# A change to a kernel

A Trainium2 kernel in raw Bass for eight cores. Each change is traced through the code before it is run; then its result is given, and at the end why.

## The inputs

From the reference program:

~~~python
kernel_name = 'mk_seq_postln_d1_jaxref_1024_255f34'
def setup_inputs(seed: int = 0):
    np.random.seed(seed)
    _w = jnp.asarray
    def _L0_attn_setup():
        import jax, jax.numpy as jnp
        import numpy as np
        D_MODEL = 1024
        N_HEADS = 16
        D_HEAD = D_MODEL // N_HEADS
        BLOCK = 128
        B, T = (2, 2048)
        def _flash_attention(Q, K, V, block_size, scale):
            Bb, H, Tt, d = Q.shape
            n_blocks = Tt // block_size
            Kb = K.reshape(Bb, H, n_blocks, block_size, d).transpose(2, 0, 1, 3, 4)
            Vb = V.reshape(Bb, H, n_blocks, block_size, d).transpose(2, 0, 1, 3, 4)
            starts = jnp.arange(n_blocks) * block_size
            q_pos = jnp.arange(Tt)
            def step(carry, xs):
                m, l, acc = carry
                kb, vb, st = xs
                scores = scale * jnp.einsum('bhtd,bhsd->bhts', Q, kb)
                kv_pos = st + jnp.arange(block_size)
                future = kv_pos[None, :] > q_pos[:, None]
                scores = jnp.where(future[None, None], -jnp.inf, scores)
                m_new = jnp.maximum(m, jnp.max(scores, axis=-1, keepdims=True))
                p = jnp.exp(scores - m_new)
                corr = jnp.exp(m - m_new)
                l = corr * l + jnp.sum(p, axis=-1, keepdims=True)
                acc = corr * acc + jnp.einsum('bhts,bhsd->bhtd', p, vb)
                return ((m_new, l, acc), None)
            m0 = jnp.full((Bb, H, Tt, 1), -jnp.inf, dtype=jnp.float32)
            l0 = jnp.zeros((Bb, H, Tt, 1), dtype=jnp.float32)
            a0 = jnp.zeros((Bb, H, Tt, d), dtype=jnp.float32)
            (m, l, acc), _ = jax.lax.scan(step, (m0, l0, a0), (Kb, Vb, starts))
            return acc / jnp.maximum(l, 1e-12)
        key = jax.random.key(seed)
        ks = jax.random.split(key, 5)
        x = jax.random.normal(ks[0], (B, T, D_MODEL), dtype=jnp.float32)
        def init_w(k):
            return jax.random.normal(k, (D_MODEL, D_MODEL), dtype=jnp.float32) / np.sqrt(D_MODEL).astype(np.float32)
        return {'x': x, 'Wq': init_w(ks[1]), 'Wk': init_w(ks[2]), 'Wv': init_w(ks[3]), 'Wo': init_w(ks[4])}
    _L0_attn_in = _L0_attn_setup()
    def _L0_ffn_setup():
        import jax, jax.numpy as jnp
        import numpy as np
        DIM = 1024
        HIDDEN = 3072
        SCALE = 1.0 / 127.0
        def _dequant(w_int, dtype):
            return w_int.astype(dtype) * jnp.asarray(SCALE, dtype)
        key = jax.random.key(seed)
        k_x, k_g, k_u, k_d = jax.random.split(key, 4)
        x = jax.random.normal(k_x, (4, 2048, DIM), dtype=jnp.float32)
        w_gate = jax.random.randint(k_g, (HIDDEN, DIM), -127, 128, dtype=jnp.int32)
        w_up = jax.random.randint(k_u, (HIDDEN, DIM), -127, 128, dtype=jnp.int32)
        w_down = jax.random.randint(k_d, (DIM, HIDDEN), -127, 128, dtype=jnp.int32)
        return {'x': x, 'w_gate': w_gate, 'w_up': w_up, 'w_down': w_down}
    _L0_ffn_in = _L0_ffn_setup()
    _d = {
        "L0_attn_x": _L0_attn_in["x"],
        "L0_attn_Wq": _L0_attn_in["Wq"],
        "L0_attn_Wk": _L0_attn_in["Wk"],
        "L0_attn_Wv": _L0_attn_in["Wv"],
        "L0_attn_Wo": _L0_attn_in["Wo"],
        "L0_ffn_w_gate": _L0_ffn_in["w_gate"],
        "L0_ffn_w_up": _L0_ffn_in["w_up"],
        "L0_ffn_w_down": _L0_ffn_in["w_down"],
    }
    _x0 = _d["L0_attn_x"]
    _d["L0_attn_x"] = jax.random.normal(jax.random.fold_in(jax.random.key(seed), 1), (4, 4096, 1024), dtype=_x0.dtype)
    del _x0
    return _d
~~~

## The kernel

This version passes the check below.

~~~python
import numpy as np
import ml_dtypes
from contextlib import ExitStack
import concourse.bass as bass
import concourse.mybir as mybir
from concourse.bass_utils import run_bass_kernel_spmd
F32 = mybir.dt.float32
BF16 = mybir.dt.bfloat16
I32 = mybir.dt.int32
AF = mybir.ActivationFunctionType
AX = mybir.AxisListType
ALU = mybir.AluOpType
SBUF_BASE = 16512
FULL_CFG = dict(D=1024, NH=16, DH=64, HID=3072, T=4096, B=4,
                SCALE=0.125, QSCALE=1.0 / 127.0, EPS=1e-5)
def _own_blocks(cfg, parity):
    return [2 * j + parity for j in range(cfg["T"] // 256)]
def _key_blocks(cfg, parity):
    out = []
    for g in range(cfg["T"] // 1024):
        out += [8 * g + 2 * j + parity for j in range(4)]
        out += [8 * g + 2 * j + 1 - parity for j in range(4)]
    return out
def preload_table_set(nc, set_name):
    from concourse.hw_specs import get_activation_tables
    names = list(get_activation_tables(nc.m.arch))
    idx = names.index(set_name)
    return nc.scalar.add_instruction(mybir.InstLoadActFuncSet(
        name=nc.get_next_instruction_name(), act_func_set_id=idx, ins=[], outs=[]))
class Sem:
    def __init__(self, stack, nc, name):
        self.h = stack.enter_context(nc.semaphore(name))
        self.n = 0
    def inc(self, instr, k=1):
        instr.then_inc(self.h, k)
        self.n += k
        return self.n
def wait(engine, sem, value):
    if value > 0:
        engine.wait_ge(sem.h, value)
def bank_steps(g):
    steps = []
    for kb in range(8 * g):
        steps.append(([(kb, 0, 512, 0)], None))
    own, oth = 8 * g, 8 * g + 4
    for base, m in ((own, 0), (oth, 1)):
        steps.append(([(base, 0, 512, 0)], (m, 1)))
    for base, m in ((own, 0), (oth, 1)):
        steps.append(([(base + 1, 128, 384, 0), (base + 3, 384, 128, 384)], (m, 384)))
    steps.append(([(own + 2, 256, 256, 0), (oth + 2, 256, 256, 256)], (2, 256)))
    return steps
def build_program(cfg):
    D, NH, HID, T = cfg["D"], cfg["NH"], cfg["HID"], cfg["T"]
    NCH = D // 128
    NHC = HID // 128
    TOWN = T // 2
    NTS = T // 512
    NBANK = TOWN // 512
    NPASS = NH // 2
    NTT = TOWN // 128
    NWB = 4
    NPT = 4
    NOS = 3
    QS = cfg["QSCALE"]
    VW = 4 * 65
    EPS = float(cfg["EPS"])
    nc = bass.Bass("TRN2", target_bir_lowering=False, num_devices=1)
    pe, dve, act, pool, sp_q = nc.tensor, nc.vector, nc.scalar, nc.gpsimd, nc.sync
    xP = nc.dram_tensor("xP", [NTS, 128, NCH * 512], F32, kind="ExternalInput").ap()
    xtok = nc.dram_tensor("xtok", [TOWN, D], F32, kind="ExternalInput").ap()
    wqP = nc.dram_tensor("wqP", [NPASS, 128, NCH * 128], F32, kind="ExternalInput").ap()
    wkP = nc.dram_tensor("wkP", [NPASS, 128, NCH * 128], F32, kind="ExternalInput").ap()
    wvP = nc.dram_tensor("wvP", [NPASS // 2, 128, NCH * 256], F32, kind="ExternalInput").ap()
    woP = nc.dram_tensor("woP", [128, NCH * D], F32, kind="ExternalInput").ap()
    wguP = nc.dram_tensor("wguP", [NHC, 128, 2 * D], I32, kind="ExternalInput").ap()
    wdP = nc.dram_tensor("wdP", [128, NHC * D], I32, kind="ExternalInput").ap()
    maskd = nc.dram_tensor("maskd", [128, 3 * 512], BF16, kind="ExternalInput").ap()
    identd = nc.dram_tensor("identd", [128, 128], BF16, kind="ExternalInput").ap()
    selfd = nc.dram_tensor("selfd", [128, 4], F32, kind="ExternalInput").ap()
    yout = nc.dram_tensor("yout", [TOWN, D], F32, kind="ExternalOutput").ap()
    linvd = nc.dram_tensor("linvd", [NPASS * NBANK, 1024], F32, kind="Internal").ap()
    wgub = nc.dram_tensor("wgub", [NHC, 128, 2 * D], BF16, kind="Internal").ap()
    wdb = nc.dram_tensor("wdb", [128, NHC * D], BF16, kind="Internal").ap()
    KB = 1024
    st = ExitStack()
    with st:
        def region(offset):
            at = [SBUF_BASE + offset]
            def place(name, shape, dtype):
                size = {F32: 4, BF16: 2}[dtype]
                for n in shape[1:]:
                    size *= n
                t = nc.alloc_sbuf_tensor_at(name, shape, dtype, offset=at[0])
                at[0] += (size + 31) // 32 * 32
                return t
            return place
        A0, B0, C0 = 0, 64 * KB, 112 * KB
        D0 = C0 + 58 * KB
        F0 = D0 + 28 * KB
        at_a = region(A0)
        xb = [at_a(f"xb{i}", [128, NCH * 512], BF16) for i in range(NTS)]
        at_a = region(A0)
        x1 = [at_a(f"x1_{t}", [128, D], F32) for t in range(NTT)]
        at_b = region(B0)
        ofm = at_b("ofm", [128, NCH * TOWN], BF16)
        wkb = [at_b(f"wkb{i}", [128, NCH * 128], BF16) for i in range(2)]
        wqb = [at_b(f"wqb{i}", [128, NCH * 128], BF16) for i in range(2)]
        wvb = [at_b(f"wvb{i}", [128, NCH * 256], BF16) for i in range(2)]
        at_b = region(B0 + 32 * KB)
        wob = at_b("wob", [128, NCH * D], BF16)
        at_b = region(B0)
        wd = at_b("wd", [128, NHC * D], BF16)
        at_c = region(C0)
        kbuf = [at_c(f"kbuf{i}", [128, T], BF16) for i in range(2)]
        qbuf = [at_c(f"qbuf{i}", [128, TOWN], BF16) for i in range(2)]
        vbuf = [at_c(f"vbuf{i}", [128, 32 * VW], BF16) for i in range(2)]
        at_c = region(C0)
        x1T = [at_c(f"x1T{i}", [128, NCH * 512], BF16) for i in range(4)]
        wgu = [at_c(f"wgu{i}", [128, 2 * D], BF16) for i in range(NWB)]
        ybf = [at_c(f"ybf{i}", [128, D], BF16) for i in range(3)]
        sgb = [at_c(f"sgb{i}", [128, 512], BF16) for i in range(2)]
        at_d = region(D0)
        pt = [at_d(f"pt{i}", [128, 1024], BF16) for i in range(NPT)]
        ostg = [at_d(f"ostg{i}", [65, 1024], F32) for i in range(NOS)]
        lb = [at_d(f"lb{i}", [64, 1024], F32) for i in range(2)]
        at_d = region(D0)
        hbuf = at_d("hbuf", [128, NHC * 512], BF16)
        at_f = region(F0)
        sq = at_f("sq", [128, 2048], BF16)
        mk = at_f("mk", [128, 3 * 512], BF16)
        ident = at_f("ident", [128, 128], BF16)
        onesb = at_f("onesb", [128, 32], BF16)
        onesf = at_f("onesf", [128, 128], F32)
        self4 = at_f("self4", [128, 4], F32)
        epsc = at_f("epsc", [128, 1], F32)
        cbias = [at_f(f"cbias{i}", [128, 1], F32) for i in range(2)]
        red = at_f("red", [128, 4], F32)
        e8 = at_f("e8", [128, 8], F32)
        kq = at_f("kq", [128, 4], F32)
        lcol = [at_f(f"lcol{i}", [128, 8], F32) for i in range(4)]
        rcol = [at_f(f"rcol{i}", [128, 8], F32) for i in range(4)]
        st6 = [at_f(f"st6_{i}", [128, 12], F32) for i in range(2)]
        mv = [at_f(f"mv{t}", [128, 8], F32) for t in range(NTT)]
        s_pe = Sem(st, nc, "s_pe")
        s_dve = Sem(st, nc, "s_dve")
        s_act = Sem(st, nc, "s_act")
        s_ini = Sem(st, nc, "s_ini")
        s_xb = [Sem(st, nc, f"s_xb{i}") for i in range(NTS)]
        s_wk = [Sem(st, nc, f"s_wk{i}") for i in range(2)]
        s_wq = [Sem(st, nc, f"s_wq{i}") for i in range(2)]
        s_wv = [Sem(st, nc, f"s_wv{i}") for i in range(2)]
        s_lc = [Sem(st, nc, f"s_lc{i}") for i in range(4)]
        s_lw = [Sem(st, nc, f"s_lw{i}") for i in range(4)]
        s_lb = [Sem(st, nc, f"s_lb{i}") for i in range(2)]
        s_wo = Sem(st, nc, "s_wo")
        s_x1 = [Sem(st, nc, f"s_x1{i}") for i in range(4)]
        s_wg = [Sem(st, nc, f"s_wg{i}") for i in range(NWB)]
        s_wd = [Sem(st, nc, f"s_wd{i}") for i in range(6)]
        s_out = Sem(st, nc, "s_out")
        s_cv = Sem(st, nc, "s_cv")
        s_ini.inc(sp_q.dma_start(mk[:, :], maskd), 16)
        s_ini.inc(sp_q.dma_start(ident[:, :], identd), 16)
        s_ini.inc(sp_q.dma_start(self4[:, :], selfd), 16)
        dve.memset(onesb[:, :], 1.0)
        dve.memset(onesf[:, :], 1.0)
        dve.memset(epsc[:, :], EPS)
        for i in range(2):
            ones_at = vbuf[i][:, :].rearrange("p (k c) -> p k c", c=65)[:, :, 64:65]
            s_dve.inc(dve.memset(ones_at, 1.0))
        preset = s_dve.n
        preload_table_set(nc, "natural_log_exp_and_others")
        wk_at, wq_at, wv_at = {}, {}, {}
        def load_wk(p):
            wk_at[p] = s_wk[p % 2].inc(pool.dma_start(wkb[p % 2][:, :], wkP[p]), 16)
        def load_wq(p):
            wq_at[p] = s_wq[p % 2].inc(pool.dma_start(wqb[p % 2][:, :], wqP[p]), 16)
        def load_wv(v):
            wv_at[v] = s_wv[v % 2].inc(pool.dma_start(wvb[v % 2][:, :], wvP[v]), 16)
        def load_x(ts):
            s_xb[ts].inc(pool.dma_start(xb[ts][:, :], xP[ts]), 16)
        load_wk(0)
        load_x(0)
        load_wq(0)
        load_wv(0)
        for ts in range(1, NTS):
            load_x(ts)
        load_wk(1)
        load_wq(1)
        load_wv(1)
        att_ps = ExitStack()
        sps = [att_ps.enter_context(nc.psum_tensor(f"sps{i}", [128, 1024], F32))
               for i in range(2)]
        ops = att_ps.enter_context(nc.psum_tensor("ops", [65, 1024], F32))
        pp = [att_ps.enter_context(nc.psum_tensor(f"pp{i}", [128, 512], F32))
              for i in range(2)]
        pp_free = [0, 0]
        pp_turn = [0]
        def next_pp():
            i = pp_turn[0] % 2
            pp_turn[0] += 1
            return i
        k_ready, q_ready, v_ready, c_ready = {}, {}, {}, {}
        def k_group(p, ts):
            i = next_pp()
            wait(pe, s_dve, pp_free[i])
            wait(pe, s_wk[p % 2], wk_at[p])
            wait(pe, s_xb[ts], 16)
            for c in range(NCH):
                mm = pe.matmul(pp[i][:, :], wkb[p % 2][:, c * 128:(c + 1) * 128],
                               xb[ts][:, c * 512:(c + 1) * 512],
                               start=(c == 0), stop=(c == NCH - 1))
                if c < NCH - 1:
                    yield 1.0
            s_pe.inc(mm)
            wait(dve, s_pe, s_pe.n)
            s_dve.inc(dve.tensor_copy(kbuf[p % 2][:, ts * 512:(ts + 1) * 512], pp[i][:, :]))
            pp_free[i] = s_dve.n
            k_ready[p] = s_dve.n
            yield 1.0
        def q_group(p, g):
            i = next_pp()
            wait(pe, s_dve, pp_free[i])
            wait(pe, s_wq[p % 2], wq_at[p])
            wait(pe, s_xb[2 * g], 16)
            for c in range(NCH):
                mm = pe.matmul(pp[i][:, :], wqb[p % 2][:, c * 128:(c + 1) * 128],
                               xb[2 * g][:, c * 512:(c + 1) * 512],
                               start=(c == 0), stop=(c == NCH - 1))
                if c < NCH - 1:
                    yield 1.0
            s_pe.inc(mm)
            wait(dve, s_pe, s_pe.n)
            s_dve.inc(dve.tensor_scalar_mul(qbuf[p % 2][:, g * 512:(g + 1) * 512],
                                            pp[i][:, :], cfg["SCALE"]))
            pp_free[i] = s_dve.n
            q_ready[p] = s_dve.n
            yield 1.0
        def v_group(v, ts, half):
            i = next_pp()
            wait(pe, s_dve, pp_free[i])
            wait(pe, s_wv[v % 2], wv_at[v])
            wait(pe, s_xb[ts], 16)
            for b in range(2):
                t0 = (2 * half + b) * 128
                for c in range(NCH):
                    mm = pe.matmul(pp[i][:, b * 256:(b + 1) * 256],
                                   xb[ts][:, c * 512 + t0:c * 512 + t0 + 128],
                                   wvb[v % 2][:, c * 256:(c + 1) * 256],
                                   start=(c == 0), stop=(c == NCH - 1))
                    if b == 0 or c < NCH - 1:
                        yield 0.52
            s_pe.inc(mm)
            wait(dve, s_pe, s_pe.n)
            kb = ts * 4 + half * 2
            dst = vbuf[v % 2][:, kb * VW:(kb + 2) * VW].rearrange(
                "p (k c) -> p k c", c=65)[:, :, 0:64]
            src = pp[i][:, :].rearrange("p (k c) -> p k c", c=64)
            s_dve.inc(dve.tensor_copy(dst, src))
            pp_free[i] = s_dve.n
            v_ready[v] = s_dve.n
            yield 0.52
        sq_free = [0]
        sq_at = [0, 0]
        nrm_at = [0, 0, 0]
        act_c = [0]
        e8_free = [0]
        def squares(p, part):
            src = (kbuf[p % 2][:, 0:2048], kbuf[p % 2][:, 2048:4096], qbuf[p % 2][:, :])[part]
            wait(dve, s_dve, max(k_ready[p], q_ready.get(p, 0)))
            wait(dve, s_pe, sq_free[0])
            for h in range(2):
                s_dve.inc(dve.tensor_mul(sq[:, h * 1024:(h + 1) * 1024],
                                         src[:, h * 1024:(h + 1) * 1024],
                                         src[:, h * 1024:(h + 1) * 1024]))
            sq_at[0] = s_dve.n
        def norms(p, part):
            i = next_pp()
            wait(pe, s_dve, max(pp_free[i], sq_at[0], preset))
            for j in range(4):
                mm = pe.matmul(pp[i][32 * j:32 * j + 32, :], onesb[:, :],
                               sq[:, j * 512:(j + 1) * 512], start=True, stop=True)
            s_pe.inc(mm)
            sq_free[0] = s_pe.n
            wait(dve, s_pe, s_pe.n)
            s_dve.inc(dve.reduce_max(red[:, part:part + 1], pp[i][:, :], axis=AX.X))
            pp_free[i] = s_dve.n
            nrm_at[part] = s_dve.n
        def spread(p):
            wait(dve, s_ini, s_ini.n)
            wait(dve, s_dve, s_dve.n)
            wait(dve, s_pe, e8_free[0])
            s_dve.inc(dve.tensor_max(red[:, 0:1], red[:, 0:1], red[:, 1:2]))
            wait(dve, s_dve, s_dve.n)
            dve.tensor_scalar_mul(e8[:, 0:4], self4[:, :], red[:, 0:1])
            s_dve.inc(dve.tensor_scalar_mul(e8[:, 4:8], self4[:, :], red[:, 2:3]))
            sq_at[1] = s_dve.n
        def gather_max(p):
            i = next_pp()
            wait(pe, s_dve, max(pp_free[i], sq_at[1]))
            e8_free[0] = s_pe.inc(pe.matmul(pp[i][:, 0:8], onesf[:, :], e8[:, :],
                                            start=True, stop=True))
            wait(dve, s_pe, s_pe.n)
            wait(dve, s_act, act_c[0])
            s_dve.inc(dve.reduce_max(kq[:, 0:2], pp[i][:, 0:8].rearrange(
                "p (a b) -> p a b", a=2), axis=AX.X))
            pp_free[i] = s_dve.n
            sq_at[1] = s_dve.n
        def roots(p):
            wait(act, s_dve, sq_at[1])
            s_act.inc(act.activation(kq[:, 2:4], kq[:, 0:2], AF.Ln))
            wait(act, s_act, s_act.n)
            act_c[0] = s_act.inc(act.activation(kq[:, 0:2], kq[:, 2:4], AF.Exp, scale=0.5))
            wait(dve, s_act, s_act.n)
            c_ready[p] = s_dve.inc(dve.scalar_tensor_tensor(
                cbias[p % 2][:, 0:1], kq[:, 0:1], -1.0, kq[:, 1:2],
                op0=ALU.mult, op1=ALU.mult))
        def bound(p):
            squares(p, 0)
            yield 0.5
            norms(p, 0)
            squares(p, 1)
            yield 1.5
            norms(p, 1)
            squares(p, 2)
            yield 1.5
            norms(p, 2)
            spread(p)
            yield 1.5
            gather_max(p)
            yield 0.5
            roots(p)
            yield 0.0
        def together(groups, stages):
            for g in groups:
                yield from g
                cost = next(stages, None)
                if cost is not None:
                    yield cost
            for cost in stages:
                yield cost
        def proj_kq(p):
            for ts in range(NTS):
                yield from k_group(p, ts)
                if ts % 2 == 1:
                    yield from q_group(p, ts // 2)
            if p + 2 < NPASS:
                wait(pool, s_pe, s_pe.n)
                load_wk(p + 2)
                load_wq(p + 2)
        def filler(p):
            if p + 1 >= NPASS:
                return
            v = (p + 2) // 2
            yield from proj_kq(p + 1)
            groups = []
            if 2 * v < NPASS:
                lo = 0 if p % 2 == 0 else NTS // 2
                groups = [v_group(v, ts, h) for ts in range(lo, lo + NTS // 2) for h in range(2)]
            yield from together(groups, bound(p + 1))
            if p % 2 == 1 and v + 1 < NPASS // 2:
                wait(pool, s_pe, s_pe.n)
                load_wv(v + 1)
        def filler_cost(p):
            if p + 1 >= NPASS:
                return 0.0
            cost = 12 * 8 + 5.5
            if 2 * ((p + 2) // 2) < NPASS:
                cost += 8 * 16 * 0.52
            return cost
        for ts in range(NTS):
            for _ in k_group(0, ts):
                pass
            if ts % 2 == 0:
                for _ in q_group(0, ts // 2):
                    pass
            if ts < NTS - 1:
                for h in range(2):
                    for _ in v_group(0, ts, h):
                        pass
            if ts == NTS // 2:
                squares(0, 0)
            if ts == NTS // 2 + 1:
                norms(0, 0)
        wait(pool, s_pe, s_pe.n)
        load_wk(2)
        load_wq(2)
        work = filler(0)
        rate = [filler_cost(0) / 68.0]
        credit = [0.0]
        def fill(least):
            if credit[0] < least:
                return
            while credit[0] > 0:
                cost = next(work, None)
                if cost is None:
                    credit[0] = 0.0
                    return
                credit[0] -= cost
        def ahead(units):
            for _ in range(units):
                next(work)
        squares(0, 1)
        for _ in v_group(0, NTS - 1, 0):
            pass
        norms(0, 1)
        squares(0, 2)
        for _ in v_group(0, NTS - 1, 1):
            pass
        norms(0, 2)
        spread(0)
        ahead(8)
        gather_max(0)
        ahead(4)
        roots(0)
        plan = []
        for p in range(NPASS):
            for g in range(NBANK):
                bs = bank_steps(g)
                for n, (segs, mask) in enumerate(bs):
                    plan.append(dict(p=p, g=g, unit=p * NBANK + g, segs=segs, mask=mask,
                                     first=(n == 0), last=(n == len(bs) - 1),
                                     opens=(g == 0 and n == 0)))
        exp_at = {}
        pt_at = {}
        pv_at = {}
        evac_at = [0]
        pending = []
        wo_ready = {}
        def scores(j):
            s = plan[j]
            p, g = s["p"], s["g"]
            buf = sps[j % 2]
            kt, qt = kbuf[p % 2], qbuf[p % 2]
            if j >= 2:
                wait(pe, s_act, exp_at[j - 2])
            if s["opens"]:
                wait(pe, s_dve, max(k_ready[p], q_ready[p]))
            for kb, q0, w, so in s["segs"]:
                for h in range(2):
                    r = slice(64 * h, 64 * h + 64)
                    mm = pe.matmul(buf[:, h * 512 + so:h * 512 + so + w],
                                   kt[r, kb * 128:kb * 128 + 128],
                                   qt[r, g * 512 + q0:g * 512 + q0 + w],
                                   start=True, stop=True)
            s_pe.inc(mm)
            wait(act, s_pe, s_pe.n)
            if s["opens"]:
                wait(act, s_dve, c_ready[p])
            exp_at[j] = s_act.inc(act.activation(pt[j % NPT][:, :], buf[:, :], AF.Exp,
                                                 bias=cbias[p % 2][:, 0:1]))
            pt_at[j] = (s_act, s_act.n)
        def masks(j):
            s = plan[j]
            if s["mask"] is None:
                return
            kind, stride = s["mask"]
            wait(dve, s_act, exp_at[j])
            if j == 0:
                wait(dve, s_ini, s_ini.n)
            t = pt[j % NPT][:, :]
            m = mk[:, kind * 512:(kind + 1) * 512]
            if stride == 1:
                tv = t.rearrange("p (h q) -> p h q", h=2)[:, :, 0:128]
                mv_ = m[:, 0:256].rearrange("p (h q) -> p h q", h=2)
            else:
                tv = t.rearrange("p (h b q) -> p h b q", h=2, q=128)[:, :, 0:4:stride // 128, :]
                mv_ = m.rearrange("p (h b q) -> p h b q", h=2, q=128)
            s_dve.inc(dve.tensor_mul(tv, tv, mv_))
            pt_at[j] = (s_dve, s_dve.n)
        def values(j, half_turn, turn_of_heads):
            s = plan[j]
            p = s["p"]
            vt = vbuf[(p // 2) % 2]
            if half_turn == 0:
                wait(pe, pt_at[j][0], pt_at[j][1])
                if s["first"]:
                    wait(pe, s_dve, evac_at[0])
                if s["opens"]:
                    wait(pe, s_dve, v_ready[p // 2])
            for kb, q0, w, so in s["segs"]:
                for half in range(2):
                    h = half ^ turn_of_heads
                    r = slice(64 * half, 64 * half + 64)
                    c0 = kb * VW + (2 * (p % 2) + h) * 65
                    mm = pe.matmul(ops[:, h * 512 + q0:h * 512 + q0 + w],
                                   vt[r, c0:c0 + 65],
                                   pt[j % NPT][r, h * 512 + so:h * 512 + so + w],
                                   start=(s["first"] and half_turn == 0),
                                   stop=(s["last"] and half_turn == 1),
                                   skip_group_check=True)
            pv_at[j] = s_pe.inc(mm)
        ostg_free = [0] * NOS
        lb_free = [0, 0]
        def unit_out(u, j):
            o = ostg[u % NOS]
            wait(dve, s_pe, pv_at[j])
            wait(dve, s_dve, ostg_free[u % NOS])
            evac_at[0] = s_dve.inc(dve.tensor_copy(o[:, :], ops[:, :]))
            i = u % 4
            wait(sp_q, s_dve, s_dve.n)
            s_lc[i].inc(sp_q.dma_start(lcol[i][:, :], o[64:65, :]), 16)
        def unit_recip(u):
            i = u % 4
            wait(dve, s_lc[i], s_lc[i].n)
            wait(dve, s_lw[i], s_lw[i].n)
            s_dve.inc(dve.reciprocal(rcol[i][:, :], lcol[i][:, :]))
            wait(sp_q, s_dve, s_dve.n)
            s_lw[i].inc(sp_q.dma_start(
                linvd[u:u + 1, :].rearrange("o (p f) -> (o p) f", f=8), rcol[i][:, :]), 16)
            wait(sp_q, s_lw[i], s_lw[i].n)
            k = u % 2
            wait(sp_q, s_dve, lb_free[k])
            s_lb[k].inc(sp_q.dma_start(
                lb[k][:, :], linvd[u:u + 1, :].partition_broadcast(64)), 16)
        def unit_scale(u):
            k = u % 2
            p, g = u // NBANK, u % NBANK
            o = ostg[u % NOS]
            wait(dve, s_lb[k], s_lb[k].n)
            for h in range(2):
                s_dve.inc(dve.tensor_mul(
                    ofm[64 * h:64 * h + 64, p * TOWN + g * 512:p * TOWN + g * 512 + 512],
                    o[0:64, h * 512:(h + 1) * 512], lb[k][:, h * 512:(h + 1) * 512]))
            ostg_free[u % NOS] = s_dve.n
            lb_free[k] = s_dve.n
            wo_ready[u] = s_dve.n
        def settle(now):
            while pending and pending[0][0] <= now:
                pending.pop(0)[1]()
        pieces = [(wgub[n], wguP[n]) for n in range(NHC)]
        pieces += [(wdb[:, n * 2 * D:(n + 1) * 2 * D], wdP[:, n * 2 * D:(n + 1) * 2 * D])
                   for n in range(NHC // 2)]
        def convert_piece():
            if pieces:
                to, of = pieces.pop(0)
                wait(pool, s_pe, s_pe.n)
                s_cv.inc(pool.dma_start(to, of), 16)
        def wo_load(n):
            s_wo.inc(pool.dma_start(wob[:, n * 2 * D:(n + 1) * 2 * D],
                                    woP[:, n * 2 * D:(n + 1) * 2 * D]), 16)
        def x1_load(t):
            s_x1[t // 4].inc(pool.dma_start(x1[t][:, :], xtok[t * 128:(t + 1) * 128, :]), 16)
        def look_ahead(j):
            nonlocal work
            if j >= NJ:
                return
            s = plan[j]
            if s["opens"] and j > 0:
                for _ in work:
                    pass
                p = s["p"]
                work = filler(p)
                rate[0] = filler_cost(p) / 67.0
                credit[0] = 0.0
            scores(j)
        def finished(j):
            done = plan[j]
            if done["last"]:
                u = done["unit"]
                unit_out(u, j)
                pending.append((j + 6, lambda u=u: unit_recip(u)))
                pending.append((j + 16, lambda u=u: unit_scale(u)))
                pending.sort(key=lambda e: e[0])
            if done["p"] < NPASS - 1:
                if j % 13 == 12:
                    convert_piece()
            else:
                n = j - (NJ - 68)
                if n < 8 and n % 2 == 0:
                    wait(pool, s_pe, s_pe.n)
                    wo_load(n // 2)
                elif n >= 8 and n % 3 == 0 and n // 3 - 3 < NTT:
                    wait(pool, s_pe, s_pe.n)
                    x1_load(n // 3 - 3)
        NJ = len(plan)
        periods = []
        for j in range(NJ):
            if periods and len(periods[-1]) == 1 and plan[periods[-1][0]]["unit"] == plan[j]["unit"]:
                periods[-1].append(j)
            else:
                periods.append([j])
        periods.append([])
        AT_END = 7.5
        scores(0)
        scores(1)
        before = []
        for n, now in enumerate(periods):
            heads = n % 2
            if before:
                wait(pe, s_pe, pv_at[before[-1]])
            for j in before:
                values(j, 1, heads)
                finished(j)
            if now and plan[now[0]]["first"]:
                steps = len(bank_steps(plan[now[0]]["g"]))
                share = max(0.0, rate[0] * steps - AT_END) / ((steps + 1) // 2)
            for j in now:
                look_ahead(j + 2)
                masks(j)
                if plan[j]["first"] and j > 0:
                    credit[0] += AT_END
                    fill(0.1)
                values(j, 0, heads)
                settle(j)
            credit[0] += share
            fill(1.0)
            before = now
        att_pe = s_pe.n
        att_act = s_act.n
        att_dve = s_dve.n
        att_ps.close()
        dps = [[st.enter_context(nc.psum_tensor(f"dps{i}_{h}", [128, 512], F32))
                for h in range(2)] for i in range(2)]
        ups = [st.enter_context(nc.psum_tensor(f"ups{i}", [128, 512], F32)) for i in range(2)]
        gps = st.enter_context(nc.psum_tensor("gps", [128, 512], F32))
        tps = st.enter_context(nc.psum_tensor("tps", [128, 1024], BF16))
        dps_free = [[(s_act, att_act)] * 2, [(s_act, att_act)] * 2]
        tps_free = [(s_dve, att_dve)]
        ybf_free = [att_pe] * 3
        ybf_at = {}
        x1T_at = {}
        def moments(t, h, ready):
            xv = x1[t][:, h * 512:(h + 1) * 512]
            wait(dve, s_dve, ready)
            s_dve.inc(dve.bn_stats(st6[t % 2][:, 6 * h:6 * h + 6], xv))
        def mean_var(t):
            m = mv[t]
            wait(dve, s_dve, s_dve.n)
            s_dve.inc(dve.bn_aggr(m[:, 0:2], st6[t % 2][:, :]))
            wait(dve, s_dve, s_dve.n)
            return s_dve.inc(dve.tensor_scalar_mul(m[:, 4:5], m[:, 0:1], -1.0))
        def rstd_shift(t, ready):
            m = mv[t]
            wait(act, s_dve, ready)
            s_act.inc(act.activation(m[:, 5:6], m[:, 1:2], AF.Ln, bias=epsc[:, 0:1]))
            wait(act, s_act, s_act.n)
            s_act.inc(act.activation(m[:, 2:3], m[:, 5:6], AF.Exp, scale=-0.5))
            wait(act, s_act, s_act.n)
            s_act.inc(act.activation(m[:, 3:4], m[:, 4:5], AF.Identity, scale=m[:, 2:3]))
            wait(act, s_act, s_act.n)
        def out_proj(t):
            g, i = t // 4, t % 2
            if t % 4 == 0:
                wait(pe, s_dve, max(wo_ready[p * NBANK + g] for p in range(NPASS)))
                if t == 0:
                    wait(pe, s_wo, s_wo.n)
            for h in range(2):
                wait(pe, dps_free[i][h][0], dps_free[i][h][1])
                for kc in range(NCH):
                    mm = pe.matmul(dps[i][h][:, :],
                                   ofm[:, kc * TOWN + t * 128:kc * TOWN + t * 128 + 128],
                                   wob[:, kc * D + h * 512:kc * D + h * 512 + 512],
                                   start=(kc == 0), stop=(kc == NCH - 1))
                s_pe.inc(mm)
                wait(dve, s_pe, s_pe.n)
                if h == 0:
                    wait(dve, s_x1[t // 4], s_x1[t // 4].n)
                xv = x1[t][:, h * 512:(h + 1) * 512]
                s_dve.inc(dve.tensor_add(xv, dps[i][h][:, :], xv))
                dps_free[i][h] = (s_dve, s_dve.n)
                moments(t, h, s_dve.n)
            ready = mean_var(t)
            rstd_shift(t, ready)
            wait(act, s_pe, ybf_free[t % 3])
            ybf_at[t] = s_act.inc(act.activation(ybf[t % 3][:, :], x1[t][:, :], AF.Identity,
                                                 bias=mv[t][:, 3:4], scale=mv[t][:, 2:3]))
        def turn(t):
            g, k = t // 4, t % 4
            wait(pe, s_act, ybf_at[t])
            wait(pe, tps_free[0][0], tps_free[0][1])
            for c in range(NCH):
                mm = pe.transpose(tps[:, c * 128:(c + 1) * 128],
                                  ybf[t % 3][:, c * 128:(c + 1) * 128], ident[:, :])
            ybf_free[t % 3] = s_pe.inc(mm)
            wait(act, s_pe, s_pe.n)
            dst = x1T[g][:, :].rearrange("p (c q) -> p c q", c=NCH)[:, :, k * 128:(k + 1) * 128]
            src = tps[:, :].rearrange("p (c q) -> p c q", c=NCH)
            x1T_at[g] = s_act.inc(act.copy(dst, src))
            tps_free[0] = (s_act, s_act.n)
        wgu_free = [att_pe] * NWB
        wgu_at = {}
        wgu_next = [0]
        def load_wgu():
            n = wgu_next[0]
            if n >= NBANK * NHC:
                return
            i = n % NWB
            wait(pool, s_pe, wgu_free[i])
            wgu_at[n] = s_wg[i].inc(pool.dma_start(wgu[i][:, :], wgub[n % NHC]), 16)
            wgu_next[0] += 1
        wd_next = [0]
        def load_wd():
            n = wd_next[0]
            if n < 6:
                s_wd[n].inc(pool.dma_start(wd[:, n * 4 * D:(n + 1) * 4 * D],
                                           wdb[:, n * 4 * D:(n + 1) * 4 * D]), 16)
                wd_next[0] += 1
        wait(pool, s_cv, s_cv.n)
        for _ in range(NWB):
            load_wgu()
        LAG = 2
        for t in range(NTT + LAG):
            if t == 2:
                settle(NJ + 100)
                ofm_done = s_dve.n
            if t >= LAG:
                turn(t - LAG)
            if t < NTT:
                out_proj(t)
            if t == NTT - 1:
                wait(pool, s_pe, s_pe.n)
        gps_free = [0]
        ups_free = [0, 0]
        sgb_free = [0, 0]
        h_at = {}
        h_free = [0]
        def gate_up(g):
            xt = x1T[g]
            wait(pe, s_act, x1T_at[g])
            for hc in range(NHC):
                n = g * NHC + hc
                i = n % NWB
                j = hc % 2
                wait(pe, s_wg[i], wgu_at[n])
                wait(pe, s_act, gps_free[0])
                if n == 0:
                    wait(pe, s_dve, max(pp_free))
                for c in range(NCH):
                    mm = pe.matmul(gps[:, :], wgu[i][:, c * 128:(c + 1) * 128],
                                   xt[:, c * 512:(c + 1) * 512],
                                   start=(c == 0), stop=(c == NCH - 1))
                g_done = s_pe.inc(mm)
                wait(pe, s_dve, ups_free[j])
                for c in range(NCH):
                    mm = pe.matmul(ups[j][:, :], wgu[i][:, D + c * 128:D + (c + 1) * 128],
                                   xt[:, c * 512:(c + 1) * 512],
                                   start=(c == 0), stop=(c == NCH - 1))
                wgu_free[i] = s_pe.inc(mm)
                wait(act, s_pe, g_done)
                wait(act, s_dve, sgb_free[j])
                gps_free[0] = s_act.inc(act.activation(sgb[j][:, :], gps[:, :], AF.Silu, scale=QS))
                wait(dve, s_pe, max(wgu_free[i], h_free[0]))
                wait(dve, s_act, s_act.n)
                h_at[hc] = s_dve.inc(dve.scalar_tensor_tensor(
                    hbuf[:, hc * 512:(hc + 1) * 512], ups[j][:, :], QS * QS, sgb[j][:, :],
                    op0=ALU.mult, op1=ALU.mult))
                ups_free[j] = s_dve.n
                sgb_free[j] = s_dve.n
                load_wgu()
                if hc % 2 == 0:
                    load_wd()
        ln2_ready = {}
        def finish_tile(t):
            rstd_shift(t, ln2_ready[t])
            if t == NTT - 1:
                both = s_act.n
                s_act.inc(act.activation(x1[t][:, 0:512], x1[t][:, 0:512], AF.Identity,
                                         bias=mv[t][:, 3:4], scale=mv[t][:, 2:3]))
                wait(sp_q, s_act, s_act.n)
                s_out.inc(sp_q.dma_start(yout[t * 128:(t + 1) * 128, 0:512],
                                         x1[t][:, 0:512]), 16)
                wait(dve, s_act, both)
                s_dve.inc(dve.tensor_scalar(x1[t][:, 512:D], x1[t][:, 512:D], mv[t][:, 2:3],
                                            mv[t][:, 3:4], ALU.mult, ALU.add))
                wait(sp_q, s_dve, s_dve.n)
                s_out.inc(sp_q.dma_start(yout[t * 128:(t + 1) * 128, 512:D],
                                         x1[t][:, 512:D]), 16)
                return
            s_act.inc(act.activation(x1[t][:, :], x1[t][:, :], AF.Identity,
                                     bias=mv[t][:, 3:4], scale=mv[t][:, 2:3]))
            wait(sp_q, s_act, s_act.n)
            s_out.inc(sp_q.dma_start(yout[t * 128:(t + 1) * 128, :], x1[t][:, :]), 16)
        def down(g):
            preload_table_set(nc, "natural_log_exp_and_others")
            for k in range(4):
                t = 4 * g + k
                i = t % 2
                for h in range(2):
                    wait(pe, dps_free[i][h][0], dps_free[i][h][1])
                    for hc in range(NHC):
                        if k == 0 and h == 0:
                            wait(pe, s_dve, h_at[hc])
                            if g == 0 and hc % 4 == 0:
                                wait(pe, s_wd[hc // 4], 16)
                        mm = pe.matmul(dps[i][h][:, :],
                                       hbuf[:, hc * 512 + k * 128:hc * 512 + k * 128 + 128],
                                       wd[:, hc * D + h * 512:hc * D + h * 512 + 512],
                                       start=(hc == 0), stop=(hc == NHC - 1))
                    s_pe.inc(mm)
                    wait(dve, s_pe, s_pe.n)
                    xv = x1[t][:, h * 512:(h + 1) * 512]
                    wait(dve, s_act, ybf_at[t])
                    s_dve.inc(dve.scalar_tensor_tensor(xv, xv, mv[t][:, 2:3], dps[i][h][:, :],
                                                       op0=ALU.mult, op1=ALU.add))
                    dps_free[i][h] = (s_dve, s_dve.n)
                    moments(t, h, s_dve.n)
                ln2_ready[t] = mean_var(t)
                if g > 0:
                    finish_tile(t - 4)
                if g == NBANK - 1:
                    finish_tile(t)
            h_free[0] = s_pe.n
        for g in range(NBANK):
            preload_table_set(nc, "silu_and_others")
            gate_up(g)
            down(g)
        wait(sp_q, s_out, s_out.n)
    return nc
def make_core_inputs(cfg, x, wq, wk, wv, wo, wg, wu, wd):
    bf = ml_dtypes.bfloat16
    tril = np.triu(np.ones((128, 128), np.float32))
    D, HID, T = cfg["D"], cfg["HID"], cfg["T"]
    nch, nhc, npass = D // 128, HID // 128, cfg["NH"] // 2
    def rows_by_chunk(w, cols):
        n = w.shape[0] // cols
        return np.ascontiguousarray(
            w.T.reshape(nch, 128, n, cols).transpose(2, 1, 0, 3)).reshape(n, 128, nch * cols)
    wqP = rows_by_chunk(wq, 128)
    wkP = rows_by_chunk(wk, 128)
    wvP = rows_by_chunk(wv, 256)
    woP = np.ascontiguousarray(
        wo.T.reshape(nch, 128, D).transpose(1, 0, 2)).reshape(128, nch * D)
    wguP = np.ascontiguousarray(np.concatenate(
        [rows_by_chunk(wg, 128), rows_by_chunk(wu, 128)], axis=2))
    wdP = np.ascontiguousarray(
        wd.T.reshape(nhc, 128, D).transpose(1, 0, 2)).reshape(128, nhc * D)
    identv = np.eye(128, dtype=np.float32).astype(bf)
    selfv = np.zeros((128, 4), np.float32)
    for s in range(4):
        selfv[32 * s, s] = 1.0
    in_maps = []
    for c in range(2 * cfg["B"]):
        b, H = c // 2, c % 2
        cols = np.concatenate([np.arange(g * 128, (g + 1) * 128) for g in _own_blocks(cfg, H)])
        keys = np.concatenate([np.arange(g * 128, (g + 1) * 128) for g in _key_blocks(cfg, H)])
        xk = x[b][keys]
        xP = np.ascontiguousarray(
            xk.reshape(T // 512, 512, nch, 128).transpose(0, 3, 2, 1)).reshape(
                T // 512, 128, nch * 512)
        other = np.full((128, 128), float(H), np.float32)
        maskv = np.concatenate([tril] * 4 + [other] * 4 + [tril, other] * 2, axis=1).astype(bf)
        in_maps.append(dict(
            xP=xP, xtok=np.ascontiguousarray(x[b][cols]), wqP=wqP, wkP=wkP, wvP=wvP,
            woP=woP, wguP=wguP, wdP=wdP, maskd=maskv, identd=identv, selfd=selfv))
    return in_maps
def assemble_output(cfg, results):
    T, D, B = cfg["T"], cfg["D"], cfg["B"]
    out = np.empty((B, T, D), np.float32)
    for c, r in enumerate(results):
        b, H = c // 2, c % 2
        cols = np.concatenate([np.arange(g * 128, (g + 1) * 128) for g in _own_blocks(cfg, H)])
        out[b, cols, :] = np.asarray(r["yout"])
    return out
def kernel(L0_attn_x, L0_attn_Wq, L0_attn_Wk, L0_attn_Wv, L0_attn_Wo,
           L0_ffn_w_gate, L0_ffn_w_up, L0_ffn_w_down):
    cfg = FULL_CFG
    x = np.ascontiguousarray(np.asarray(L0_attn_x, dtype=np.float32))
    in_maps = make_core_inputs(
        cfg, x,
        np.asarray(L0_attn_Wq, np.float32), np.asarray(L0_attn_Wk, np.float32),
        np.asarray(L0_attn_Wv, np.float32), np.asarray(L0_attn_Wo, np.float32),
        np.asarray(L0_ffn_w_gate, np.int32), np.asarray(L0_ffn_w_up, np.int32),
        np.asarray(L0_ffn_w_down, np.int32))
    nc = build_program(cfg)
    res = run_bass_kernel_spmd(nc, in_maps, core_ids=list(range(2 * cfg["B"])))
    return assemble_output(cfg, res.results)
~~~

## The check

Each version is built for the chip and then run in the instruction-level simulator with its race detector on. The run must end, and the outputs must be finite and agree with the reference within bounds. A version can fail by a data race, a semaphore race, a deadlock, NaN or inf, wrong values, a read of memory that it has not written, or a refusal by the build. The simulator fills memory that was never written with NaN and refuses most reads of bytes that still belong to an earlier tile. The race detector takes semaphore waits and drains, with what follows from them, as order. Queue order serves between TensorE's matmuls and transposes, except in the row-tile case below; on another engine it does not order a compute instruction's write after an earlier compute instruction's read, whatever the distance. It also counts as data races, when nothing orders them, two engines on one PSUM bank and 32-partition quadrant, reads included; two matmuls from different row tiles of one tiling mode into one bank and quadrant; and two Pool instructions in which different Q7 cores both read or both write the same 16 partitions, the cores being counted from each operand's start partition. A wait on an engine's compute instruction covers its earlier compute instructions. Most reads of SBUF or PSUM bytes last written under another tensor's name are refused, padding included.

## Change 1, to the kernel above

~~~diff
--- before.py
+++ after.py
@@ -59,7 +59,7 @@
     NPASS = NH // 2
     NTT = TOWN // 128
     NWB = 4
-    NPT = 4
+    NPT = 6
     NOS = 3
     QS = cfg["QSCALE"]
     VW = 4 * 65
@@ -96,7 +96,7 @@
             return place
         A0, B0, C0 = 0, 64 * KB, 112 * KB
         D0 = C0 + 58 * KB
-        F0 = D0 + 28 * KB
+        F0 = D0 + 32 * KB
         at_a = region(A0)
         xb = [at_a(f"xb{i}", [128, NCH * 512], BF16) for i in range(NTS)]
         at_a = region(A0)
@@ -558,8 +558,8 @@
             if done["last"]:
                 u = done["unit"]
                 unit_out(u, j)
-                pending.append((j + 6, lambda u=u: unit_recip(u)))
-                pending.append((j + 16, lambda u=u: unit_scale(u)))
+                pending.append((j + 9, lambda u=u: unit_recip(u)))
+                pending.append((j + 22, lambda u=u: unit_scale(u)))
                 pending.sort(key=lambda e: e[0])
             if done["p"] < NPASS - 1:
                 if j % 13 == 12:
@@ -579,32 +579,37 @@
                 periods[-1].append(j)
             else:
                 periods.append([j])
-        periods.append([])
+        periods += [[], []]
         AT_END = 7.5
         scores(0)
         scores(1)
-        before = []
+        begun, fresh = [], []
         for n, now in enumerate(periods):
             heads = n % 2
-            if before:
-                wait(pe, s_pe, pv_at[before[-1]])
-            for j in before:
+            if begun:
+                wait(pe, s_pe, pv_at[begun[-1]])
+            for j in begun:
                 values(j, 1, heads)
                 finished(j)
             if now and plan[now[0]]["first"]:
                 steps = len(bank_steps(plan[now[0]]["g"]))
                 share = max(0.0, rate[0] * steps - AT_END) / ((steps + 1) // 2)
+            new_bank = bool(fresh) and plan[fresh[0]]["first"] and fresh[0] > 0
+            if not new_bank:
+                for j in fresh:
+                    values(j, 0, heads)
             for j in now:
                 look_ahead(j + 2)
                 masks(j)
-                if plan[j]["first"] and j > 0:
-                    credit[0] += AT_END
-                    fill(0.1)
-                values(j, 0, heads)
                 settle(j)
+            if new_bank:
+                credit[0] += AT_END
             credit[0] += share
             fill(1.0)
-            before = now
+            if new_bank:
+                for j in fresh:
+                    values(j, 0, heads)
+            begun, fresh = fresh, now
         att_pe = s_pe.n
         att_act = s_act.n
         att_dve = s_dve.n
~~~

### Trace

1. Hunks in order.
   - `NPT = 6` adds `pt4` and `pt5` and makes slots `j % 6`.
   - `F0 = D0 + 32 * KB` moves `sq`, `mk`, `ident`, `onesb`, `onesf`, `self4`, `epsc`, `cbias`, `red`, `e8`, `kq`, `lcol`, `rcol`, `st6` and `mv` up by 4 KiB.
   - The delays become `j + 9` for `unit_recip` and `j + 22` for `unit_scale`. These touch `lcol`, `rcol`, `linvd`, `lb`, `ostg` and `ofm`.
   - `periods += [[], []]` adds a second drain trip.
   - The loop now carries `begun` and `fresh`. The half-turn 0 `values` run one period later, and for a new bank they follow `fill`. This touches `ops`, `pt`, `pv_at` and `evac_at`.

2. Region D. `pt` takes 6 x 1024 x 2 = 12288 bytes, `ostg` 3 x 4096 = 12288 and `lb` 2 x 4096 = 8192. The sum is 32768, exactly 32 KiB, so D does not run into F. `hbuf` takes 24 x 512 x 2 = 24576 and fits too.

3. Region F and the top of SBUF: does the shifted region still fit? D0 is 112 + 58 = 170 KiB, so F0 is now 202 KiB = 206848. With `SBUF_BASE` 16512 the region starts at 223360. Sizes, each rounded to 32:
   - `sq` 4096, `mk` 3072 (running 7168)
   - `ident` 256 (7424), `onesb` 64 (7488), `onesf` 512 (8000)
   - `self4` 32 and `epsc` 32 (8064), two `cbias` 64 (8128)
   - `red`, `e8`, `kq` 96 (8224)
   - four `lcol` 128 and four `rcol` 128 (8480)
   - two `st6` of 48, rounded to 64, 128 (8608)
   - sixteen `mv` of 32, 512 (9120)

   The end is 223360 + 9120 = 232480. The Trainium skill's SBUF page gives 224 KiB active per partition on trn2, which is 229376, and calls the space above it an unbacked address hole. The end is 3104 bytes past that.

4. Is the base perhaps relative, or a term miscounted? 16512 is the 16 KiB descriptor scratch plus 128 bytes, so it reads as an absolute address. With F0 at 198 KiB the earlier end was 219264 + 9120 = 228384, or 992 bytes under 229376. The old layout therefore fits the same limit with less than 1 KiB spare, and the added 4096 bytes cannot fit. The first tensor across the limit is `mk`: it starts at 223360 + 4096 = 227456 and ends at 230528. Everything from `ident` on lies wholly above 229376.

5. Does slack elsewhere absorb it? `kbuf` 16384, `qbuf` 8192 and `vbuf` 2 x 16640 sum to 57856 of the 59392 bytes of C. Those 1536 spare bytes are not reclaimed, because D0 is fixed at `C0 + 58 * KB`. The overrun stands. The body of `alloc_sbuf_tensor_at` is not printed, so the exact form of its bounds test is not visible.

6. The `pt` slots under the new lag: can the exponential for j+2 overwrite a slot still to be read? Take regular two-step periods, period n holding j = 2n and 2n+1. `look_ahead(2n+2)` writes slot (2n+2) % 6, last used by step 2n-4. That step is in period n-2, which is `begun`, and its `values(j, 1, heads)` was issued at the top of the trip. The line `wait(act, s_pe, s_pe.n)` in `scores` then covers it. One-step periods, which arise since units have 5, 13, 21 or 29 steps, also leave j-4 in period n-2 or older. With periods {0,1}, {2,3}, {4}, {5,6}: at j = 5 the write for 7 hits slot 1, and step 1 is long finished.

7. Row tiles into `ops`. On trip n the half-turn 1 of `begun` and half-turn 0 of `fresh` share `heads`, so each row half goes to one bank throughout the trip. On the next trip the mapping flips. Is that flip fenced? The last `values` of the trip before was `fresh[-1]`, which is now `begun[-1]`, and `wait(pe, s_pe, pv_at[begun[-1]])` fences it. Step j receives parity n+1 and then n+2, so both key halves reach both heads.

8. A new bank. Unit 0 ends with period {4}, and unit 1 opens with {5,6}. When `fresh` is {5,6}, `begun` is {4}. Its half-turn 1 and `unit_out` come at the top of the trip, setting `evac_at[0]`. `values(5, 0, heads)` comes after `fill` and waits for that value before its `start`. No old accumulation follows the clear.

9. Unit delays. Is `ostg` reused before `unit_scale(u-3)` is queued? The ends of units u-3 and u are at least 5+13+21 = 39 steps apart, more than 22. For `lb`, `unit_recip(u)` needs `unit_scale(u-2)` first. The closest spacing is 5+13 = 18, and 18 + 9 = 27 exceeds 22. `lcol` has four slots, so it is looser still. The leftovers run in `settle(NJ + 100)` at t = 2, ahead of `out_proj(4)`, while `out_proj(0)` needs only g = 0 units, whose last ends 64 steps before the end.

10. The tail and the other buffers. With two empty periods, the first issues half-turn 0 of the last step and the second its half-turn 1 and `finished`, so all banks are evacuated before `att_pe` is read. `share` is set on trip 0, since `plan[0]["first"]` is true. In pass p the filler first projects into `kbuf[(p+1)%2]`, whose last `scores` were queued earlier. It reaches the old `vbuf` only after 96 matmuls of projection, well after the lagging `values` of the pass before. No cycle of waits shows up.

11. Weighing. The loop rewrite holds on order, slots and accumulation. The layout does not: region F ends at 232480 against 229376, and `mk` is the first tensor past the end. This is certain on every schedule and is met at allocation, before any instruction runs. The forecast is a refusal by the build for lack of space. Should allocation let it through, the same fault would appear as an out-of-bounds access on `mk` or `ident`, which is less likely.

Verdict before the run: the build refuses it (chance of passing: 4 in 100).

### Result

The version was refused by the build.

~~~text
AssertionError: SBUF tensor mk_108 at offset=227456 size=3072 overflows SBUF (230528 > 229376)
  line 869, in kernel: nc = build_program(cfg)
  line 130, in build_program: mk = at_f("mk", [128, 3 * 512], BF16)
  line 93, in place: t = nc.alloc_sbuf_tensor_at(name, shape, dtype, offset=at[0])
~~~

## Trying a fix

Steps 3 and 4 of the trace found this: mk at 227456 with size 3072 ends at 230528, past 229376. NPT = 6 must stay for the lag, so region D gives up one 4096-byte ostg buffer; unit_scale must then precede unit_out two units later.

~~~diff
--- before.py
+++ after.py
@@ -61,5 +61,5 @@
     NWB = 4
     NPT = 6
-    NOS = 3
+    NOS = 2
     QS = cfg["QSCALE"]
     VW = 4 * 65
@@ -97,5 +97,5 @@
         A0, B0, C0 = 0, 64 * KB, 112 * KB
         D0 = C0 + 58 * KB
-        F0 = D0 + 32 * KB
+        F0 = D0 + 28 * KB
         at_a = region(A0)
         xb = [at_a(f"xb{i}", [128, NCH * 512], BF16) for i in range(NTS)]
@@ -560,5 +560,5 @@
                 unit_out(u, j)
                 pending.append((j + 9, lambda u=u: unit_recip(u)))
-                pending.append((j + 22, lambda u=u: unit_scale(u)))
+                pending.append((j + 18, lambda u=u: unit_scale(u)))
                 pending.sort(key=lambda e: e[0])
             if done["p"] < NPASS - 1:
~~~

Region D holds 12288 + 8192 + 8192 = 28672 bytes, exactly 28 KiB, and F ends at 228384, 992 bytes below the limit. The new risk is ostg with two buffers. Ends of units two apart are at least 13 + 5 = 18 steps apart, so unit_scale at j + 18 is queued before the lagging unit_out. The pt slots and the lb order still hold. A pass is likely, with the loop rewrite as the remaining doubt. Chance of passing: 88 in 100.

The patched version passed the check.

The run confirms that the layout builds and that two `ostg` buffers with `j + 18` pass the check; the patched version was not run on a chip. The patch cures the fault and keeps `NPT = 6` and the later `values`. It gives up the third `ostg` buffer and part of the added `unit_scale` delay. The 1536 spare bytes of region C would not do alone. No hunk was tested by itself.

## Why change 1 failed

The deciding rule is that a tensor must end within the 224 KiB of a partition that the Trainium skill's SBUF page gives as active on trn2; the allocator's assertion applies it at each placement. Before the change, region F was protected by 992 spare bytes, fewer than the 4096 by which the change moved it.

On a chip. The build refuses this version, so no program exists and nothing reaches a chip.

The trace in hindsight. The forecast was right. Step 3 decided it, and its sums hold. Step 4's reading of 16512 as an absolute base is settled by the message's offset, and step 5's doubt about the unseen bounds test by the assertion.

Step 9's "64 steps before the end" is loose: after the last g = 0 unit come 13 + 21 + 29 = 63 steps. Its conclusion is unaffected.

The build stopped before the ordering of steps 6 to 10 could be run on this version. The patched version ran the same lagging loop with six `pt` slots and passed. Step 9's case of three `ostg` buffers with `j + 22` was never run.

To carry over. When a change adds buffers to hand-placed SBUF regions and shifts a later region's base, add that later region up in bytes from the absolute base to 229376, not only the region that grew.
